# A change to a kernel

A Trainium2 kernel in Tile for eight cores. Each change is traced through the code before it is run; then its result is given, and at the end why.

## The inputs

From the reference program:

~~~python
kernel_name = 'mk_vit_tower_cls_d1_tok_img256_r4_d1f86f'
~~~

The reference program's inputs, by name, type and shape, before any split over the cores:

~~~text
x: bfloat16 [64, 64, 64, 1]
cls_tok: bfloat16 [1, 1, 64]
L0_tok_p_w: bfloat16 [3, 32]
L0_tok_p_b: bfloat16 [32]
L0_tok_fw1: bfloat16 [4, 32, 32, 12, 12, 2]
L0_tok_fw2: bfloat16 [4, 32, 32, 12, 12, 2]
L0_tok_w_w: bfloat16 [4, 32, 32]
L0_tok_w_b: bfloat16 [4, 32]
L0_tok_bn_g: bfloat16 [4, 32]
L0_tok_bn_b: bfloat16 [4, 32]
L0_tok_q_w: bfloat16 [32, 1]
L0_tok_q_b: bfloat16 [1]
L0_attn_kln_weight: bfloat16 [8, 1, 8]
L0_attn_kln_bias: bfloat16 [8, 1, 8]
L0_attn_vln_weight: bfloat16 [8, 1, 8]
L0_attn_vln_bias: bfloat16 [8, 1, 8]
L0_ffn_router_w: bfloat16 [8, 64]
L0_ffn_w1: bfloat16 [8, 64, 64]
L0_ffn_b1: bfloat16 [8, 64]
L0_ffn_w2: bfloat16 [8, 64, 64]
L0_ffn_b2: bfloat16 [8, 64]
~~~

## The kernel

This version passes the check below. Parts that the changes do not touch are left out, as marked.

~~~python
import numpy as np
import concourse.bass as bass
import concourse.tile as tile
from concourse import mybir
F16 = mybir.dt.float16
F32 = mybir.dt.float32
BF = mybir.dt.bfloat16
I32 = mybir.dt.int32
ALU = mybir.AluOpType
AF = mybir.ActivationFunctionType
AX = mybir.AxisListType
MW = 28
NTOT = 64.0 * 4096.0
KORD = [0, 3, 6, 9, 12, 1, 4, 7, 10, 2, 5, 8, 11]
def input_shard_spec():
    return {"x": (("core_a", "core_b", "hbm"), None, None, None)}
class _Pack:
    def __init__(self, dt):
        self.cols, self.at, self.n, self.dt = [], {}, 0, dt
    def add(self, name, a):
        a = np.asarray(a, np.float64)
        full = np.zeros((128, a.shape[1]))
        full[: a.shape[0]] = a
        self.at[name] = (self.n, a.shape[1], a.shape[0])
        self.n += a.shape[1]
        self.cols.append(full)
    def data(self):
        return np.ascontiguousarray(np.concatenate(self.cols, 1).astype(self.dt))
def _tables():
# ... lines 30 to 40 left out
    th = 2 * np.pi * np.outer(n, ky) / 64
# ... lines 42 to 63 left out
    def basis(q, r):
        if r < 4:
            if r < 2:
                a = 2 * np.pi * 3 * q * n / 64
                return (np.cos(a) if r == 1 else -np.sin(a)) / 8
            k = 3 * (q + 1)
        else:
            k = 3 * q + (1 if r < 6 else 2)
        a = 2 * np.pi * k * n / 64
        return (np.cos(a) if r % 2 == 0 else np.sin(a)) / 8
# ... lines 74 to 86 left out
    I = np.eye(128)
    S = np.eye(128, k=32)
# ... lines 89 to 94 left out
    er.add("rep", np.tile(np.eye(32), (1, 4)))
    er.add("m128", 2 * np.kron(np.eye(4), np.ones((32, 32))))
    er.add("mp", np.kron(np.eye(2), np.kron(np.ones((32, 1)), np.eye(2))))
    er.add("rep2", np.tile(np.repeat(np.eye(32), 2, 1), (1, 2)))
    f.add("d32", np.tile(np.eye(32), (4, 1)))
    er.add("ytab", n[None] * np.ones((64, 1)))
    sel = np.zeros((8, 4, 2, 64))
# ... lines 102 to 105 left out
    s.add("dl", np.tile(np.eye(8).reshape(1, 64), (64, 1)))
# ... lines 107 to 109 left out
    er.add("lm", np.tile(np.eye(4), (4, 1)))
    f.add("eps", np.full((128, 1), 1e-5))
    f.add("onerow", np.ones((1, 128)))
    f.add("Sel2", np.tile(2 * np.eye(32), (4, 1)))
# ... lines 114 to 125 left out
    for g_ in range(2):
        m11[g_ * 4 : g_ * 4 + 4, g_] = np.eye(4)
        m11[8:10, g_] = 1 / 63.0
        m11[10, g_] = 1
    f.add("m11", m11.reshape(11, 8))
    U = np.zeros((64, 4))
# ... lines 132 to 134 left out
    for fi, ft in enumerate(feats):
        C = np.stack([c1.T @ ft, s1.T @ ft], 1)
# ... lines 137 to 142 left out
    rows = np.stack([np.tile(n, 64), np.repeat(n, 64), np.ones(4096)])
    return er, h, f, s, Scc, rows
def kernel(tc, ins, outs, dbg=None):
    from contextlib import ExitStack
    with ExitStack() as ctx:
        _body(ctx, tc, ins, outs, dbg)
def _body(ctx, tc, ins, outs, dbg):
# ... lines 150 to 159 left out
    cp = ctx.enter_context(tc.tile_pool(name="const", bufs=1))
    wp = ctx.enter_context(tc.tile_pool(name="wpool", bufs=1))
    vp = ctx.enter_context(tc.tile_pool(name="vpool", bufs=2))
    sp = ctx.enter_context(tc.tile_pool(name="work", bufs=1))
    sm = ctx.enter_context(tc.tile_pool(name="small", bufs=1))
    pt = ctx.enter_context(tc.tile_pool(name="pst", bufs=2, space=bass.MemoryType.PSUM))
    pA = ctx.enter_context(tc.tile_pool(name="psA", bufs=2, space=bass.MemoryType.PSUM))
    pg = ctx.enter_context(tc.tile_pool(name="psg", bufs=3, space=bass.MemoryType.PSUM))
    pG = ctx.enter_context(tc.tile_pool(name="psG", bufs=1, space=bass.MemoryType.PSUM))
    mm = nc.tensor.matmul
    x = ins["x"]
    xT = cp.tile([64, 8, 64], BF, name="xT")
    nc.sync.dma_start(out=xT[:], in_=x[:, :, :, 0].rearrange("b x y -> x b y"))
    et = cp.tile([128, er.n], F16, name="et")
    nc.scalar.dma_start(out=et[:], in_=ed[:, :])
    ht = cp.tile([128, h.n], F16, name="ht")
    def H(nm, rows=None, base=0):
        tb, pk = (et, er) if nm in er.at else (ht, h)
        o, w, r = pk.at[nm]
        return tb[base : base + (rows or r), o : o + w]
    fw = [ins["L0_tok_fw1"], ins["L0_tok_fw2"]]
    raws = []
    def load_raw(l, mid=None, gate=None):
        raw = wp.tile([128, 2, 32, 72], BF, name="raw", bufs=1)
        if gate is not None:
            nc.vector.tensor_copy(raw[0:1, 0, 0, 0:1], gate)
        for sg in range(2):
            for q in range(4):
                k0 = 3 * q if sg == 0 else 9 - 3 * q
                src = fw[sg][l, :, :, k0 : k0 + 3, :, :].rearrange("i o k y r -> i o (k y r)")
                nc.sync.dma_start(out=raw[q * 32 : q * 32 + 32, sg], in_=src)
            if mid is not None and sg == 0:
                mid()
        raws.append(raw)
    Ssb = sp.tile([16, 1728], F16, name="Ssb", tag="Yt")
    nc.scalar.dma_start(out=Ssb[4:16], in_=scd[:, :])
    wst = cp.tile([32, 4, 32], BF, name="wst")
    load_raw(0, lambda: nc.sync.dma_start(out=wst[:], in_=ins["L0_tok_w_w"].rearrange("l c d -> c l d")))
    raw_img = vp.tile([8, 4096], BF, name="vs", bufs=1)
# ... lines 199 to 201 left out
    p4b = cp.tile([4, 32], BF, name="p4b")
    nc.scalar.dma_start(out=p4b[0:3], in_=pw[:, :])
    nc.scalar.dma_start(out=p4b[3:4], in_=pb.rearrange("(o c) -> o c", o=1))
    ft = cp.tile([128, f.n], F32, name="ft")
    nc.sync.dma_start(out=ft[:], in_=fd[:, :])
    def Fc(nm):
        o, w, r = f.at[nm]
        return ft[:r, o : o + w]
    wblk = [wp.tile([128, 72, 128, 2], BF, name=f"wblk{i}") for i in range(2)]
    z0 = wblk[0][:].rearrange("p m o r -> p (m o r)").bitcast(F32)
    nc.vector.memset(z0[:, 1536:3072], 0.0)
    nc.vector.memset(z0[:, 4608:6144], 0.0)
    nc.gpsimd.memset(z0[:, 6144:9216], 0.0)
    nc.gpsimd.memset(z0[:, 3072:4608], 0.0)
    Ysb = sp.tile([128, 3, 8, 64], F16, name="Ysb")
    nc.gpsimd.memset(Ysb[:].rearrange("p j b m -> p (j b m)").bitcast(F32), 0.0)
    img = vp.tile([128, 4096], BF, name="v", bufs=1)
    nc.gpsimd.memset(img[:].bitcast(F32), 0.0)
    nc.gpsimd.tensor_copy(img[0:8].rearrange("p (y x) -> p y x", y=64), raw_img[:].rearrange("p (x y) -> p y x", y=64))
    nc.gpsimd.dma_start(out=img[8:11], in_=rowd[:, :])
    def prep_unit(l, sg, q, eng, j0=0, j1=3):
        wf = wblk[l % 2][:].rearrange("p m o r -> p m (o r)")[:, :, q * 64 : q * 64 + 64]
        rf = raws[l][:].rearrange("p s o m -> p s (o m)")[:, sg]
        if eng == "a":
            return nc.scalar.activation(
                wf[q * 32 : q * 32 + 32, sg * 36 + j0 * 12 : sg * 36 + j1 * 12].rearrange("p m (o r) -> p m o r", r=2),
                rf[q * 32 : q * 32 + 32].rearrange("p (o m r) -> p m o r", o=32, r=2)[:, j0 * 12 : j1 * 12],
                AF.Copy,
            )
        o_ = wf.bitcast(I32)[q * 32 : q * 32 + 32, sg * 36 + j0 * 12 : sg * 36 + j1 * 12]
        i_ = rf.bitcast(I32)[q * 32 : q * 32 + 32].rearrange("p (o m) -> p m o", o=32)[:, j0 * 12 : j1 * 12]
        return (nc.vector if eng == "v" else nc.gpsimd).tensor_copy(o_, i_)
    pus = []
    warm = cp.tile([128, 1], F32, name="warm")
    nc.vector.memset(warm[:], 1.0)
    nc.scalar.activation(warm[:], warm[:], AF.Sqrt)
    Xpad = sp.tile([128, 1744], F16, name="Xpad")
# ... lines 239 to 242 left out
    a0 = pg.tile([128, 8, 13], F32, name="g")
# ... lines 244 to 247 left out
    pwp = pA.tile([32, 4], F32, name="A")
    mm(pwp[:], p4b[:], H("I")[0:4, 0:4], start=True, stop=True)
    A0T = sp.tile([128, 8, 13], F16, name="A0T")
# ... lines 251 to 254 left out
    def xstage(ps, bi, lt):
        F2 = H("F2")
        g = ps[:, bi, :].rearrange("p (g c) -> p g c", g=6)
        mm(g[:, 0], lt(0), F2[:, 0:36], start=True, stop=True)
        mm(g[:, 3], lt(1), F2[:, 36:72], start=True, stop=True)
        mm(g[:, 1:6:4], lt(5), F2, start=True, stop=True)
        return mm(g[:, 2:5:2], lt(9), F2, start=True, stop=True)
    pwT = cp.tile([32, 4], BF, name="pwT")
    nc.vector.tensor_copy(pwT[:], pwp[:])
    lift = cp.tile([16, 4, 32], BF, name="lift")
    liftr = pg.tile([16, 32], F32, name="g")
    mm(liftr[:], H("r4"), p4b[:], start=True, stop=True)
    nc.vector.tensor_tensor(
        out=lift[:], in0=liftr[:].unsqueeze(1).broadcast_to([16, 4, 32]),
        in1=H("lm").unsqueeze(2).broadcast_to([16, 4, 32]), op=ALU.mult,
    )
    for bp in range(4):
        ps = pg.tile([4, 2, 216], F32, name="g")
# ... lines 273 to 275 left out
        o_ = Ssb[0:4, :].rearrange("p (m b) -> p m b", b=8)[:, :, bp * 2 : bp * 2 + 2]
        if bp % 2 == 0:
            nc.scalar.activation(o_, ps[:].rearrange("p b m -> p m b"), AF.Copy)
        else:
            nc.vector.tensor_copy(o_, ps[:].rearrange("p b m -> p m b"))
    Xf = Xall
    pe_ = prep_unit(0, 0, 1, "a", 1)
    with tc.issue_after(pe_.ins):
        for c in range(4):
            ps = pg.tile([128, 432], F32, name="g")
            mm(ps[:], lift[:].rearrange("p g c -> p (g c)"), Ssb[:, c * 432 : c * 432 + 432], start=True, stop=True)
            (nc.scalar.copy if c % 2 else nc.vector.tensor_copy)(Xf[:, c * 432 : c * 432 + 432], ps[:])
    def p4v(ap):
        return ap.rearrange("p (g d t) -> p g d t", g=2, t=2)
    def dvw(ap):
        return ap.unsqueeze(1).unsqueeze(3).broadcast_to([ap.shape[0], 2, 32, 2])
    def mvw(ap):
        return ap.rearrange("p (g t) -> p g t", t=2).unsqueeze(2).broadcast_to([ap.shape[0], 2, 32, 2])
    wstf = wst[:].rearrange("c l d -> c (l d)")
    wrp = pg.tile([128, 2, 128], F32, name="g")
    mm(wrp[:, 0], H("rep")[0:32], wstf, start=True, stop=True)
    mm(wrp[:, 1], H("rep2")[0:32], wstf, start=True, stop=True)
    wst_b = cp.tile([128, 4, 32], BF, name="wst_b")
    nc.vector.tensor_copy(wst_b[:].rearrange("p l d -> p (l d)"), wrp[:, 0])
    wsf = cp.tile([128, 4, 32], F32, name="wsf")
    nc.vector.tensor_copy(wsf[:].rearrange("p l d -> p (l d)"), wrp[:, 1])
    wbs = cp.tile([128, 4, 128], BF, name="wbs")
    wb2 = cp.tile([128, 4, 4, 32], BF, name="wb2")
    wb4 = cp.tile([128, 4, 4, 32], BF, name="wb4")
    m128 = H("m128").rearrange("p (g d) -> p g d", g=4)
    for l in range(1):
        nc.vector.tensor_tensor(
            out=wb2[:, l], in0=wst_b[:, l].unsqueeze(1).broadcast_to([128, 4, 32]), in1=m128, op=ALU.mult
        )
        nc.vector.tensor_scalar(out=wb4[:, l], in0=wb2[:, l], scalar1=2.0, scalar2=None, op0=ALU.mult)
        nc.vector.tensor_tensor(out=p4v(wbs[:, l]), in0=dvw(wsf[:, l]), in1=mvw(H("mp")), op=ALU.mult)
    w0f = cp.tile([128, 4, 32], F32, name="w0f")
# ... lines 313 to 317 left out
    ):
        pu_ = prep_unit(0, sg, q, eng, j0, j1)
        if eng == "v" and sg == 1:
            pus.append(pu_.ins)
    nc.sync.dma_start(out=ht[:], in_=hd[:, :])
    gbrow = cp.tile([128, 2, 4, 32], BF, name="gbrow")
    for i, nm in enumerate(("g", "b")):
        nc.sync.dma_start(
            out=gbrow[:, i].rearrange("p l d -> p (l d)"),
            in_=ins["L0_tok_bn_" + nm].rearrange("(o l) d -> o (l d)", o=1).broadcast_to([128, 128]),
        )
    qrow = cp.tile([128, 32], BF, name="qrow")
    nc.sync.dma_start(out=qrow[:], in_=ins["L0_tok_q_w"].rearrange("d o -> o d").broadcast_to([128, 32]))
    qb = cp.tile([128, 1], BF, name="qb")
    nc.sync.dma_start(out=qb[:], in_=ins["L0_tok_q_b"][:].rearrange("(o d) -> o d", o=1).broadcast_to([128, 1]))
    st = cp.tile([128, s.n], F16, name="st")
    def Sc_(nm):
        o, w, r = s.at[nm]
        return st[:r, o : o + w]
    hT = cp.tile([128, 5, 64], F32, name="hT")
    clsb = cp.tile([128, 64], BF, name="clsb")
    nc.sync.dma_start(out=clsb[:], in_=ins["cls_tok"].rearrange("a b c -> (a b) c").broadcast_to([128, 64]))
    lnp = cp.tile([128, 4, 64], BF, name="lnp")
    for i, nm in enumerate(("kln_weight", "kln_bias", "vln_weight", "vln_bias")):
        nc.sync.dma_start(
            out=lnp[:, i], in_=ins["L0_attn_" + nm].rearrange("h o d -> o (h d)").broadcast_to([128, 64])
        )
    rwT = cp.tile([64, 8], BF, name="rwT")
    nc.sync.dma_start(out=rwT[:], in_=ins["L0_ffn_router_w"].rearrange("e d -> d e"))
    w1 = cp.tile([64, 8, 64], BF, name="w1")
    nc.sync.dma_start(out=w1[:], in_=ins["L0_ffn_w1"].rearrange("e d f -> d e f"))
    w2 = cp.tile([128, 4, 64], BF, name="w2")
    nc.sync.dma_start(out=w2[:], in_=ins["L0_ffn_w2"].rearrange("(p e) f d -> (e f) p d", e=2))
    b1 = cp.tile([128, 4], BF, name="b1")
    nc.sync.dma_start(out=b1[:], in_=ins["L0_ffn_b1"].rearrange("(p e) f -> (e f) p", e=2))
    b1T = cp.tile([4, 128], BF, name="b1T")
    nc.sync.dma_start(out=b1T[:], in_=ins["L0_ffn_b1"].rearrange("(p e) f -> p (e f)", e=2))
    b2 = cp.tile([8, 64], BF, name="b2")
    nc.sync.dma_start(out=b2[:], in_=ins["L0_ffn_b2"][:, :])
    nc.sync.dma_start(out=st[:], in_=sd[:, :])
    _ = wblk[1][:].rearrange("p m o r -> p (m o r)").bitcast(F32)
    for lo, hi in ((1152, 2304), (2304, 4608), (4608, 6912)):
        nc.gpsimd.memset(z1[:, lo:hi], 0.0)
    gw = cp.tile([128, 4, 640], F16, name="gw")
    bT = cp.tile([64, 640], F16, name="bT")
    cT = cp.tile([8, 640], F16, name="cT")
    for t in (gw[:, :, 520:640], bT[:, 520:640], cT[:, 520:640]):
        nc.gpsimd.memset(t, 0.0)
    eng = {"n": 0}
    t_ins = []
    def evac(o_, i_, pat="va"):
        e = pat[eng["n"] % len(pat)]
        eng["n"] += 1
        if e == "v":
            nc.vector.tensor_copy(o_, i_)
        else:
            nc.scalar.activation(o_, i_, AF.Copy)
    def busy(n, after, pool=pt, tag="t", gate=None):
        with tc.issue_after(after):
            ps = pool.tile([128, 512], F32, name=tag)
            if gate is not None:
                gt = sm.tile([128, 1], F16, name="gt", bufs=2)
                nc.gpsimd.tensor_copy(gt[:], gate)
                mm(ps[:, 0:1], H("I"), gt[:], start=True, stop=True)
            for _ in range(n):
                mm(ps[:], H("I"), H("E20"), start=True, stop=True)
    def last_group(v_cur, Zt, wsS, vs, l):
        for h_ in range(2):
            u = pg.tile([128, 256], F32, name="g")
# ... lines 387 to 400 left out
    def u_loop(l, v_cur, Zt, wsS, vs_old, zscale, late):
        vs = vs_old if vs_old is not None else vp.tile([128, 32, 256], F16, name="vs", bufs=1)
        ATsb = sp.tile([128, 2, 2, 13, 64], F16, name="ATsb", tag="ATsb")
        G = pG.tile([128, 128], F32, name="G")
        Asb = [vp.tile([128, 13, 2, 64], F16, name=f"Asb{bg}", bufs=1) for bg in range(2)]
        aps = {}
        def f1g(yg):
            c = yg // 4
            if yg % 4 == 0:
                for bg in range(2):
                    aps[bg] = pA.tile([128, 8, 52], F32, name="A")
            def gm(bg, h_):
                vb = vs[:, yg * 2 + h_, bg * 128 : bg * 128 + 128]
                return mm(
                    G[:], vb, vb, start=yg == 0 and bg == 0 and h_ == 0,
                    stop=yg == 15 and bg == 1 and h_ == 1,
                )
            for bg in range(2):
# ... lines 419 to 423 left out
                if yg % 4 == 3:
# ... lines 425 to 428 left out
                    else:
                        nc.scalar.activation(o_, i_, AF.Copy)
            if yg == 15:
                with tc.issue_after(f_mm.ins):
                    for k in range(4):
                        g_mm = gm(k // 2, k % 2)
            return g_mm.ins
        for yg in range(16):
            if yg == 15:
# ... lines 438 to 440 left out
            u = pg.tile([128, 2, 256], F32, name="g")
# ... lines 442 to 455 left out
            if yg % 2 == 0:
                r_ = nc.scalar.activation(o_, i_, AF.Relu)
            else:
                nc.vector.tensor_scalar(out=o_, in0=i_, scalar1=0.0, scalar2=None, op0=ALU.max)
            if yg == 0 and late:
                with tc.issue_after(r_.ins):
                    nc.scalar.activation(late[2][0], late[2][1], AF.Copy)
            if yg in (1, 3, 5):
                zscale(yg * 2 + 2, 4)
# ... lines 465 to 471 left out
        for bg in range(2):
            for n_, (k0, k1) in enumerate(((0, 8), (8, 13)) if bg == 0 else ((0, 6), (6, 10), (10, 13))):
                if bg == 0:
                    tp = pt.tile([128, 8, 128], F16, name="t")
                elif n_ < 2:
                    tp = pA.tile([128, 8, 128], F16, name="A")
                else:
                    tp = pt.tile([128, 8, 128], F16, name="t")
                for i in range(k1 - k0):
                    nc.tensor.transpose(tp[:, i, :], Asb[bg][:, k0 + i].rearrange("p s y -> p (s y)"), H("I"))
                o_ = ATsb[:, bg, :, k0:k1].rearrange("p g k m -> p k g m")
                i_ = tp[:, 0 : k1 - k0].rearrange("p k (g m) -> p k g m", g=2)
                if n_ % 2 == 0:
                    nc.vector.tensor_copy(o_, i_)
                else:
                    nc.scalar.activation(o_, i_, AF.Copy)
        for bg in range(2):
            for bp in range(2):
                if bg == 1 and bp == 1:
                    ps = pA.tile([128, 2, 216], F32, name="A")
                else:
                    ps = pg.tile([128, 2, 216], F32, name="g")
# ... lines 494 to 500 left out
        v_new = vp.tile([128, 2, 4096], F16, name="v", bufs=1)
        with tc.issue_after(x_mm.ins):
            to_channels(vs, v_new, [(0, 0)], "v")
        return vs, G, v_new
    def to_channels(vs, v, parts, engs, late=None, wide=False, n0=0):
        for n_, ((c, bg), e) in enumerate(zip(parts, engs), n0):
            if wide and n_ % 2:
                tp = pg.tile([128, 8, 128], F16, name="g")
            else:
                tp = pt.tile([128, 8, 128], F16, name="t")
            for i in range(8):
                t_ = nc.tensor.transpose(tp[:, i, :], vs[:, c * 8 + i, bg * 128 : bg * 128 + 128], H("I"))
            t_ins.append(t_.ins)
            o_, i_ = v[:, bg, c * 1024 : c * 1024 + 1024], tp[:].rearrange("p i f -> p (i f)")
            if late is not None:
                late.append((o_, i_))
            elif e == "a":
                nc.scalar.activation(o_, i_, AF.Copy)
            else:
                nc.vector.tensor_copy(o_, i_)
    v_cur = img
    G = None
    for l in range(4):
        W = wblk[l % 2]
        Yt = sp.tile([128, 12, 128], F16, name="Yt", tag="Yt")
        rp = pG.tile([1, 64], F32, name="G", tag="G")
        T3 = sm.tile([128, 3], F32, name="T3")
        def mix(j):
            yp = pg.tile([128, 512], F32, name="g")
# ... lines 530 to 549 left out
        def tpose(j):
            tp = pt.tile([128, 8, 128], F16, name="t")
            for bp in range(4):
                nc.tensor.transpose(
                    tp[:, bp, :], Ysb[:, j, bp * 2 : bp * 2 + 2, :].rearrange("p b m -> p (b m)"), H("I")
                )
            if j == 1:
                nc.vector.tensor_copy(Yt[:, j * 4 : j * 4 + 4], tp[:, 0:4])
            else:
                nc.scalar.activation(Yt[:, j * 4 : j * 4 + 4], tp[:, 0:4], AF.Copy)
        def stat(j):
            V = pA.tile([128, 2, 12, 2, 8], F32, name="A")
# ... lines 562 to 576 left out
            jv = sm.tile([128, 48, 8], F16, name="jv")
# ... lines 578 to 580 left out
            )
            return v_mm.ins, j_.ins
        if l < 3:
            Zsb = sp.tile([128, 16, 4, 32, 2], F16, name="Zsb")
            Zt = sp.tile([128, 16, 4, 32, 2], F16, name="Zt")
            zf, ztf = (t[:].rearrange("p g b r t -> p g b (r t)").bitcast(F32) for t in (Zsb, Zt))
        def zstep(b):
            zp = pg.tile([128, 512], F32, name="g")
# ... lines 589 to 598 left out
            else:
                nc.scalar.activation(o_, i_, AF.Copy)
            if b % 2 and b < 7:
                zturn(b)
            return z_mm.ins
        ones_ = []
        def zturn(b):
            if True:
                ones_.append(nc.gpsimd.memset(Zsb[0:32, :, b // 2, 0:4, :], 1.0))
                zt_ = nc.vector.transpose(ztf[:, :, b // 2, :], zf[:, :, b // 2, :])
            return zt_.ins
        def gram(j1_):
            nonlocal_kk = []
            hp = pg.tile([128, 32], F32, name="g")
            PP = sm.tile([128, 32], F32, name="PP")
            if l == 0:
                mm(hp[0:4], Gf[:], Pf[:], start=True, stop=True)
                with tc.issue_after(j1_):
                    nc.vector.tensor_tensor(out=PP[0:4], in0=hp[0:4], in1=Pf[:], op=ALU.mult)
                nonlocal_kk.append(4)
            else:
                Gm = sm.tile([128, 128], F32, name="Gm")
                nc.vector.tensor_tensor(out=p4v(Gm[:]), in0=p4v(G[:]), in1=mvw(H("mp")), op=ALU.mult)
                mm(hp[:], Gm[:], wsf[:, l], start=True, stop=True)
                with tc.issue_after(j1_):
                    nc.vector.tensor_tensor(out=PP[:], in0=hp[:], in1=wsf[:, l], op=ALU.mult)
                nonlocal_kk.append(128)
            return PP, nonlocal_kk[0]
        mix(0)
        mix(1)
# ... lines 629 to 635 left out
        if l == 0:
            with tc.issue_after(pus[0]), tc.issue_after(pus[1]), tc.issue_after(pus[2]), tc.issue_after(pus[3]), tc.issue_after(v0):
                pw11 = cp.tile([32, 11], BF, name="pw11")
                nc.vector.tensor_copy(pw11[:, 0:8], pwT[:, 0:1].broadcast_to([32, 8]))
                nc.vector.tensor_copy(pw11[:, 8:11], pwT[:, 1:4])
                p11 = pA.tile([11, 32], F32, name="A")
                mm(p11[:], pw11[:], wst_b[0:32, 0, :], start=True, stop=True)
                lsk = cp.tile([128, 2, 128], F16, name="lsk")
                nc.vector.memset(lsk[:], 0.0)
                p4 = pg.tile([4, 32], F32, name="g")
                mm(p4[:], pwT[:], wst_b[0:32, 0, :], start=True, stop=True)
                Pf = cp.tile([4, 32], F32, name="Pf")
                nc.vector.tensor_copy(Pf[:], p4[:])
                T4 = cp.tile([64, 4], F32, name="T4")
                T4z = cp.tile([64, 4], F32, name="T4z")
                jk = sp.tile([64, 512], F32, name="jk", tag="ATsb")
# ... lines 652 to 656 left out
                nc.vector.scalar_tensor_tensor(
                    out=jk[:].rearrange("p (b y) -> p b y", b=8), in0=xT[:], scalar=1.0 / 63, in1=H("ytab").unsqueeze(1).broadcast_to([64, 8, 64]), op0=ALU.mult, op1=ALU.mult, accum_out=T4[:, 2:3]
                )
                nc.vector.tensor_reduce(out=T4[:, 3:4], in_=xTf, axis=AX.X, op=ALU.add)
                nc.vector.tensor_tensor(out=T4[:, 1:2], in0=T4[:, 3:4], in1=Fc("xcol"), op=ALU.mult)
                nc.vector.tensor_copy(T4z[:, 1:4], T4[:, 1:4])
                g4 = pg.tile([4, 4], F32, name="g")
                mm(g4[:], Fc("U"), T4[:], start=True, stop=False)
                mm(g4[:], T4z[:], Fc("U"), start=False, stop=True)
                Gf = cp.tile([4, 4], F32, name="Gf")
# ... lines 667 to 673 left out
        yd = sm.tile([128, 2], F32, name="yd")
# ... lines 675 to 683 left out
        with tc.high_priority(offset=400):
            rp_mm = mm(rp[:, 0:32], T3[:, 2:3], Fc("Sel2"), start=False, stop=True)
            mine = sm.tile([1, 64], F32, name="mine")
# ... lines 687 to 708 left out
        every = sm.tile([8, 64], F32, name="every")
# ... lines 710 to 716 left out
        with tc.high_priority(offset=400):
            cb = pA.tile([128, 64], F32, name="A")
            cb_mm = mm(cb[:], Fc("rnb"), every[:], start=True, stop=True)
            mean = cb[:, 32:64]
            rs = sm.tile([128, 32], F32, name="rs")
            me_ = sm.tile([128, 32], F32, name="me_")
# ... lines 723 to 725 left out
            if l < 3:
                with tc.issue_after(rsub.ins):
                    z7 = zturn(7)
            rsq = nc.scalar.activation(rs[:], rs[:], AF.Sqrt, bias=Fc("eps"))
            nc.vector.reciprocal(rs[:], rs[:])
        if l == 0:
            load_raw(1, gate=me_[0:1, 0:1])
        if l == 3:
            with tc.issue_after(rsq.ins):
                for k in (0, 3):
                    nc.scalar.activation(late[k][0], late[k][1], AF.Copy)
            with tc.issue_after(rsub.ins):
                nc.vector.tensor_copy(late[1][0], late[1][1])
# ... lines 739 to 742 left out
        if l:
# ... lines 744 to 746 left out
            with tc.issue_after(rsq.ins):
                for o_, i_ in late[:2]:
                    nc.scalar.activation(o_, i_, AF.Copy)
        with tc.high_priority(offset=400):
            sX = sm.tile([128, 32, 2], F16, name="sX")
            def d2(ap):
                return ap.unsqueeze(2).broadcast_to([ap.shape[0], 32, 2])
            nc.vector.tensor_tensor(out=sX[:], in0=d2(rs[:]), in1=d2(gbrow[:, 0, l]), op=ALU.mult)
            mb = sm.tile([4, 32], F32, name="mb")
            mb_ = nc.vector.tensor_tensor(out=mb[:], in0=mean[0:4], in1=sX[0:4, :, 0], op=ALU.mult)
            with tc.issue_after(mb_.ins):
                wsS = sm.tile([128, 2, 128], F16, name="wsS")
                sSf = sX[:].rearrange("p d t -> p (d t)")
                if l == 0:
                    nc.vector.tensor_tensor(
                        out=wsS[:].rearrange("p b (g m) -> p (b g) m", g=2),
                        in1=sSf.unsqueeze(1).broadcast_to([128, 4, 64]),
                        in0=lsk[:].rearrange("p b (g m) -> p (b g) m", g=2), op=ALU.mult,
                    )
                else:
                    nc.vector.tensor_tensor(
                        out=wsS[:, 0].rearrange("p (g m) -> p g m", g=2),
                        in1=sSf.unsqueeze(1).broadcast_to([128, 2, 64]),
                        in0=wbs[:, l].rearrange("p (g m) -> p g m", g=2), op=ALU.mult,
                    )
            sx_ = nc.vector.tensor_tensor(out=sX[0:4], in0=d2(gbrow[0:4, 1, l]), in1=d2(mb[:]), op=ALU.subtract)
        with tc.issue_after(ones_[-1].ins):
            if l == 0:
                nc.gpsimd.memset(z1[:, 6912:9216], 0.0)
            elif l == 1:
                nc.gpsimd.memset(z0[:, 0:1536], 0.0)
            for u, (sg, q) in enumerate([(a, b) for a in range(2) for b in range(4)]):
                pp_ = prep_unit(l + 1, sg, q, "p")
        sXf = sX[:].rearrange("p d t -> p (d t)")
        def zscale(g0, gn, Zt=Zt, sXf=sXf):
            z_ = Zt[:, g0 : g0 + gn].rearrange("p g b o t -> p (g b) (o t)")
            nc.vector.tensor_tensor(out=z_, in0=z_, in1=sXf.unsqueeze(1).broadcast_to([128, gn * 4, 64]), op=ALU.mult)
        zscale(0, 2)
        zscale(2, 2)
# ... lines 786 to 789 left out
        if l == 0:
          with tc.issue_after(pp_.ins):
            for m_ in range(1, 4):
                nc.gpsimd.tensor_tensor(
                    out=wb2[:, m_], in0=wst_b[:, m_].unsqueeze(1).broadcast_to([128, 4, 32]), in1=m128, op=ALU.mult
                )
                nc.gpsimd.tensor_scalar(out=wb4[:, m_], in0=wb2[:, m_], scalar1=2.0, scalar2=None, op0=ALU.mult)
                nc.gpsimd.tensor_tensor(out=p4v(wbs[:, m_]), in0=dvw(wsf[:, m_]), in1=mvw(H("mp")), op=ALU.mult)
            gq = cp.tile([128, 32], F32, name="gq")
            nc.gpsimd.tensor_tensor(out=gq[:], in0=gbrow[:, 0, 3], in1=qrow[:], op=ALU.mult)
            gqd = cp.tile([128, 32], F32, name="gqd")
            nc.gpsimd.tensor_tensor(out=gqd[:], in0=gq[:], in1=Fc("d32"), op=ALU.mult)
            wgq = cp.tile([128, 32], F32, name="wgq")
            nc.gpsimd.tensor_tensor(out=wgq[:], in0=gq[:], in1=wsf[:, 3], op=ALU.mult)
          with tc.issue_after(sx_.ins):
            bq = cp.tile([128, 32], F32, name="bq")
            c0 = cp.tile([128, 1], F32, name="c0")
# ... lines 807 to 813 left out
    jq = sm.tile([128, 32], F32, name="jq")
    acol = sm.tile([128, 3], F32, name="acol")
# ... lines 816 to 818 left out
    Aq = sm.tile([128, 4], F16, name="Aq")
    nc.vector.tensor_scalar(out=Aq[:], in0=H("m4"), scalar1=acol[:, 0:1], scalar2=None, op0=ALU.mult)
    jw = sm.tile([128, 32], F32, name="jw")
# ... lines 822 to 824 left out
    wa = sm.tile([128, 4], F16, name="wa")
# ... lines 826 to 832 left out
    ac = sm.tile([128, 1], F32, name="ac")
    nc.vector.tensor_tensor(out=ac[:], in0=c0[:], in1=acol[:, 2:3], op=ALU.subtract)
    yq = pg.tile([48, 3, 8, 4], F32, name="g")
# ... lines 836 to 838 left out
    Yp = sm.tile([48, 3, 32], F16, name="Yp")
    nc.vector.tensor_copy(Yp[:].rearrange("p j m -> p (j m)"), yq[:].rearrange("p j b q -> p (j b q)"))
    hps = [pA.tile([128, 4, 32], F32, name="A") for _ in range(2)]
    zq = pg.tile([128, 128], F32, name="g")
# ... lines 843 to 851 left out
    Zq = sm.tile([128, 2, 64], F16, name="Zq")
    nc.vector.tensor_copy(Zq[:].rearrange("p r y -> p (r y)"), zq[:])
    B3 = Sc_("B3").rearrange("p (r b x) -> p r b x", r=2, b=8)
    for b in range(8):
        for r2 in range(2):
# ... lines 857 to 861 left out
    busy(7, b3_mm.ins, pg, "g")
    nc.gpsimd.tensor_copy(hT[:, 4], clsb[:])
    for bg in range(2):
        hv = hps[bg][:].rearrange("p (g t) y -> p g t y", t=2)
        for y2 in range(2):
            for t in range(2):
# ... lines 868 to 870 left out
                if bg == 0:
                    nc.scalar.activation(o_, i_, AF.Identity, bias=a_)
                else:
                    nc.vector.tensor_scalar(out=o_, in0=i_, scalar1=a_, scalar2=None, op0=ALU.add)
    if dbg is not None:
        dbg("hT", hT)
    def bc(ap, n):
        return ap.unsqueeze(2).broadcast_to([128, ap.shape[1], n])
    h40 = hT[:].rearrange("p k (h d) -> p (k h) d", d=8)
    mh = sm.tile([128, 40], F32, name="mh")
    nc.vector.tensor_reduce(out=mh[:], in_=h40, axis=AX.X, op=ALU.add)
    dd = sp.tile([128, 40, 8], F32, name="dd", tag="lnd")
# ... lines 883 to 885 left out
    d2 = sp.tile([128, 40, 8], F32, name="d2", tag="lnq")
    nc.scalar.activation(d2[:], dd[:], AF.Square)
    mh5 = mh[:].rearrange("p (k h) -> p k h", h=8)
    mu = sm.tile([128, 5], F32, name="mu")
    nc.vector.tensor_reduce(out=mu[:], in_=mh5, axis=AX.X, op=ALU.add)
    busy(4, b3_mm.ins, pg, "g", gate=mu[:, 0:1])
    me = sm.tile([128, 5, 8], F32, name="me")
# ... lines 893 to 896 left out
    qv = sm.tile([128, 40], F32, name="qv")
    nc.vector.tensor_reduce(out=qv[:], in_=d2[:], axis=AX.X, op=ALU.add)
    sv = sm.tile([128, 40], F32, name="sv")
    nc.scalar.activation(sv[:], qv[:], AF.Sqrt, scale=1.0 / 7)
    nc.vector.scalar_tensor_tensor(
        out=me[:], in0=me[:], scalar=0.125, in1=qv[:].rearrange("p (k h) -> p k h", h=8), op0=ALU.mult, op1=ALU.add
    )
    rt = sm.tile([128, 5], F32, name="rt")
    nc.vector.tensor_reduce(out=rt[:], in_=me[:], axis=AX.X, op=ALU.add)
    nc.scalar.activation(rt[:], rt[:], AF.Sqrt, scale=1.0 / 64, bias=Fc("eps"))
    busy(3, b3_mm.ins, pg, "g", gate=rt[:, 0:1])
    fa = sm.tile([128, 5, 8], F32, name="fa")
    nc.vector.scalar_tensor_tensor(
        out=fa[:], in0=bc(rt[:], 8), scalar=1e-5, in1=sv[:].rearrange("p (k h) -> p k h", h=8), op0=ALU.mult, op1=ALU.add
    )
    nc.vector.reciprocal(fa[:], fa[:])
    nh = sp.tile([128, 5, 64], F16, name="nh")
    nc.vector.tensor_tensor(
# ... lines 915 to 917 left out
    r1 = sm.tile([128, 5], F32, name="r1")
    nc.vector.reciprocal(r1[:], rt[:])
    nmr = sm.tile([128, 5], F32, name="nmr")
    nc.vector.scalar_tensor_tensor(out=nmr[:], in0=mu[:], scalar=-1.0 / 64, in1=r1[:], op0=ALU.mult, op1=ALU.mult)
    kt = sp.tile([128, 5, 64], F16, name="kvh0")
    vt = sp.tile([128, 5, 64], F16, name="kvh1")
    for i, t in ((0, kt), (2, vt)):
        nc.vector.tensor_tensor(out=t[:], in0=nh[:], in1=lnp[:, i].unsqueeze(1).broadcast_to([128, 5, 64]), op=ALU.mult)
    for i, t in ((1, kt), (3, vt)):
        nc.vector.tensor_tensor(out=t[:], in0=t[:], in1=lnp[:, i].unsqueeze(1).broadcast_to([128, 5, 64]), op=ALU.add)
    xah = sp.tile([128, 5, 64], F16, name="xah")
    for i in range(5):
        if i < 3:
            nc.scalar.activation(xah[:, i], hT[:, i], AF.Identity, scale=r1[:, i : i + 1], bias=nmr[:, i : i + 1])
        else:
            nc.gpsimd.tensor_scalar(
                out=xah[:, i], in0=hT[:, i], scalar1=r1[:, i : i + 1], scalar2=nmr[:, i : i + 1],
                op0=ALU.mult, op1=ALU.add,
            )
    hx = sp.tile([128, 5, 64], F32, name="hx")
    nc.gpsimd.tensor_tensor(out=hx[:], in0=hT[:], in1=xah[:], op=ALU.add)
    def transposeT(src, name):
        tp = pt.tile([64, 5, 128], F16, name="t")
        for i in range(5):
            t_ = nc.tensor.transpose(tp[:, i, :], src[:, i, :], H("I"))
        t_ins.append(t_.ins)
        r = sp.tile([64, 5, 128], F16, name=name)
        nc.scalar.activation(r[:], tp[:], AF.Copy)
        return r
    xaT = transposeT(xah, "xaT")
    KV = sp.tile([64, 8, 64], F16, name="KV")
    kvps = [pA.tile([64, 4, 64], F32, name="A") for _ in range(2)]
# ... lines 950 to 957 left out
    qm = sp.tile([64, 8, 8], F16, name="qm")
    for i in range(2):
        nc.vector.tensor_tensor(
            out=KV[:, i::2, :], in0=kvps[i][:], in1=Fc("kvm").unsqueeze(1).broadcast_to([64, 4, 64]), op=ALU.mult
        )
    nc.vector.tensor_tensor(
        out=qm[:].rearrange("p a b -> p (a b)"), in0=Sc_("dl"), in1=xaT[:, 4, 0:1].broadcast_to([64, 64]), op=ALU.mult
    )
    op_ = pg.tile([128, 5, 64], F32, name="g")
# ... lines 967 to 969 left out
    opc = pg.tile([8, 64], F32, name="g")
# ... lines 971 to 973 left out
    h2 = sp.tile([128, 5, 64], F32, name="h2")
    nc.gpsimd.memset(h2[:, 4], 0.0)
    nc.vector.tensor_tensor(out=h2[:, 0:4], in0=hx[:, 0:4], in1=op_[:, 0:4], op=ALU.add)
    nc.vector.tensor_tensor(out=h2[0:8, 4], in0=hx[0:8, 4], in1=opc[:], op=ALU.add)
    if dbg is not None:
        dbg("h2", h2)
    def p65(t):
        return t[:, 0:520].rearrange("p (b n) -> p b n", n=65)
    bs = sm.tile([128, 5, 6], F32, name="bs")
    bm = sm.tile([128, 5, 2], F32, name="bm")
    for i in range(5):
        nc.vector.bn_stats(out=bs[:, i, :], in_=h2[:, i, :])
    for i in range(5):
        nc.vector.bn_aggr(out=bm[:, i, :], in_=bs[:, i, :])
    busy(3, opc_mm.ins, pg, "g", gate=bm[:, 0, 0:1])
    r2_ = sm.tile([128, 5], F32, name="r2_")
    nc.scalar.activation(r2_[:], bm[:, :, 1], AF.Sqrt, bias=Fc("eps"))
    dummy = sm.tile([128, 1], F32, name="dummy")
    nc.scalar.activation(dummy[:], r2_[:, 0:1], AF.Exp)
    r3 = sm.tile([128, 5], F32, name="r3")
    nc.vector.reciprocal(r3[:], r2_[:])
    tnh = sp.tile([128, 5, 64], F16, name="tnh")
    for i in range(5):
        (nc.vector if i < 4 else nc.gpsimd).tensor_scalar(
            out=tnh[:, i], in0=h2[:, i], scalar1=bm[:, i, 0:1], scalar2=r3[:, i : i + 1],
            op0=ALU.subtract, op1=ALU.mult,
        )
    base = sp.tile([128, 5, 64], F16, name="base")
    nc.vector.tensor_tensor(out=base[:], in0=h2[:], in1=tnh[:], op=ALU.add)
    tp = pt.tile([64, 5, 128], F16, name="t")
    for i in range(5):
        tn_ = nc.tensor.transpose(tp[:, i, :], tnh[:, i, :], H("I"))
    btp = pt.tile([64, 5, 128], F16, name="t")
    busy(1, tn_.ins, pg, "g")
    with tc.issue_after(tn_.ins):
        for i in range(5):
            nc.tensor.transpose(btp[:, i, :], base[:, i, :], H("I"))
    nc.scalar.activation(p65(bT)[:, :, 1:65], btp[:, 0:4].rearrange("p k (t x) -> p (k t) x", t=2), AF.Copy)
    nc.scalar.activation(p65(bT)[:, :, 0], btp[:, 4, 0:8], AF.Copy)
    tT = sp.tile([64, 5, 128], F16, name="tT")
    nc.vector.tensor_copy(tT[:], tp[:])
    fo = pG.tile([128, 5, 64], F32, name="G")
    def tok(ap, i):
        return ap[:, i:640:5]
    I64 = H("I")[0:64, 0:64]
    lg = pg.tile([128, 5, 8], F32, name="g")
    for i in range(5):
        lg_ = mm(lg[:, i, :], tT[:, i, :], rwT[:], start=True, stop=True)
    mx = sm.tile([128, 5, 8], F32, name="mx")
    for i in range(5):
        nc.vector.max(out=mx[:, i, :], in_=lg[:, i, :])
    ee = sm.tile([128, 5, 8], F32, name="ee")
    nc.vector.tensor_tensor(out=ee[:], in0=lg[:], in1=mx[:, :, 0:1].broadcast_to([128, 5, 8]), op=ALU.subtract)
    ee_ = nc.scalar.activation(ee[:], ee[:], AF.Exp)
    mk = sm.tile([128, 5, 8], F32, name="mk")
    nc.vector.tensor_tensor(out=mk[:], in0=lg[:], in1=mx[:, :, 1:2].broadcast_to([128, 5, 8]), op=ALU.is_ge)
    b1f = sm.tile([128, 4], F32, name="b1f")
    nc.vector.scalar_tensor_tensor(
        out=b1f[:], in0=ee[:, 0, 0:4], scalar=0.0, in1=b1[:], op0=ALU.mult, op1=ALU.add
    )
    nc.vector.tensor_tensor(out=mk[:], in0=mk[:], in1=ee[:], op=ALU.mult)
    ss = sm.tile([128, 5], F32, name="ss")
    nc.vector.tensor_reduce(out=ss[:], in_=ee[:], axis=AX.X, op=ALU.add)
    s2_ = sm.tile([128, 5], F32, name="s2_")
    nc.vector.tensor_reduce(out=s2_[:], in_=mk[:], axis=AX.X, op=ALU.add)
    nc.vector.scalar_tensor_tensor(out=s2_[:], in0=ss[:], scalar=1e-12, in1=s2_[:], op0=ALU.mult, op1=ALU.max)
    nc.vector.reciprocal(s2_[:], s2_[:])
    cmb = sm.tile([128, 5, 8], F16, name="cmb")
    nc.vector.tensor_tensor(out=cmb[:], in0=mk[:], in1=s2_[:].unsqueeze(2).broadcast_to([128, 5, 8]), op=ALU.mult)
    tTf = tT[:].rearrange("p k t -> p (k t)")
    hhs = []
    gcl = pA.tile([128, 4, 8], F32, name="A")
    for p in range(4):
        w1p = w1[:, 2 * p : 2 * p + 2, :].rearrange("d e f -> d (e f)")
        hh = pg.tile([128, 512], F32, name="g") if p < 3 else pA.tile([128, 512], F32, name="A")
        mm(hh[:], w1p, tTf[:, 0:512], start=True, stop=True)
        hhs.append(hh)
    for p in range(4):
        w1p = w1[:, 2 * p : 2 * p + 2, :].rearrange("d e f -> d (e f)")
        mm(gcl[:, p, :], w1p, tTf[:, 512:520], start=p == 0, stop=False)
    mm(gcl[:].rearrange("p a b -> p (a b)"), b1T[:], Sc_("i4"), start=False, stop=True)
    for i in range(5):
        i_mm = mm(fo[:, i, :], tok(bT[:], i), I64, start=i == 0, stop=False)
    gls = []
    for p in range(4):
        gl = sp.tile([128, 512], F16, name=f"gl{p}", tag=f"gl{p}")
        nc.scalar.activation(gl[:], hhs[p][:], AF.Gelu, bias=b1f[:, p : p + 1])
        gls.append(gl)
    glc = sp.tile([128, 4, 8], F16, name="glc")
    with tc.issue_after(ee_.ins):
        nc.scalar.activation(glc[:], gcl[:], AF.Gelu)
    ctp = pt.tile([8, 5, 128], F16, name="t")
    for i in range(5):
        c_mm = nc.tensor.transpose(ctp[:, i, :], cmb[:, i, :], H("I"))
    nc.vector.tensor_copy(p65(cT)[:, :, 1:65], ctp[:, 0:4].rearrange("p k (t x) -> p (k t) x", t=2))
    nc.vector.tensor_copy(p65(cT)[:, :, 0], ctp[:, 4, 0:8])
    sel = Sc_("sel")
    cbs = {}
    for p in (0, 2, 1, 3):
        if p == 0:
            cbp = pt.tile([128, 8, 64], F32, name="t")
        else:
            cbp = pg.tile([128, 8, 64], F32, name="g")
        cb_ = mm(cbp[:], sel[:, p * 128 : p * 128 + 128], p65(cT)[:, :, 1:65], start=True, stop=True)
        cbs[p] = cbp
        if p == 0:
            gcc = pt.tile([128, 4, 8], F32, name="t")
            for k in range(4):
                mm(gcc[:, k, :], sel[:, k * 128 : k * 128 + 128], p65(cT)[:, :, 0], start=k == 0, stop=k == 3)
    for p in range(4):
        o_, g_ = p65(gw[:, p])[:, :, 1:65], gls[p][:].rearrange("p (b x) -> p b x", b=8)
        if p < 2:
            nc.vector.tensor_tensor(out=o_, in0=g_, in1=cbs[p][:], op=ALU.mult)
            if p == 0:
              with tc.issue_after(ee_.ins):
                nc.vector.tensor_tensor(out=gw[:, :, 0:520].rearrange("p a (b n) -> p a b n", n=65)[:, :, :, 0], in0=glc[:], in1=gcc[:], op=ALU.mult)
        else:
            cs = sp.tile([128, 8, 64], F16, name=f"cs{p}")
            nc.scalar.activation(cs[:], cbs[p][:], AF.Copy)
            nc.vector.tensor_tensor(out=o_, in0=g_, in1=cs[:], op=ALU.mult)
    with tc.issue_after(cb_.ins):
        for i in range(5):
            mm(fo[:, i, :], tok(cT[:], i), b2[:], start=False, stop=False)
    for p in range(4):
        for i in range(5):
            mm(fo[:, i, :], tok(gw[:, p], i), w2[:, p, :], start=False, stop=p == 3 and i == 4)
    res = sp.tile([104, 320], BF, name="res")
    nc.vector.tensor_copy(res[:], fo[0:104].rearrange("p i d -> p (i d)"))
    ev = sp.tile([104, 8, 320], BF, name="ev", tag="Zt")
    with tc.collective(replica_groups=[list(range(8))], shared_outs=[ev[:]], sems=1) as cc:
        (recv,) = cc.sems
        cc.remote_dma_broadcast_einops(ev[:], res[:], remote_sem=recv, repeat="R p f -> S p R f")
        cc.wait_inc(recv, 16, acquire=[ev[:]])
    ov = out.rearrange("m n d -> (m n d)").rearrange("(r p f) -> p r f", r=8, p=104)
    nc.sync.dma_start(out=ov[:, 0:4], in_=ev[:, 0:4])
    nc.scalar.dma_start(out=ov[:, 4:8], in_=ev[:, 4:8])
~~~

## The check

Each version is built for the chip and then run in the instruction-level simulator with its race detector on. The run must end, and the outputs must be finite and agree with the reference within bounds. A version can fail by a data race, a semaphore race, a deadlock, NaN or inf, wrong values, a read of memory that it has not written, or a refusal by the build. The simulator fills memory that was never written with NaN and refuses most reads of bytes that still belong to an earlier tile. Tile gives a tile its slot at its first write; tiles of one tag take their slots in the order in which the code first writes them, while other ready work may be reordered; a deadlock over slots is found when the kernel is built.

## Change 1, to the kernel above

~~~diff
--- before.py
+++ after.py
@@ -989,7 +989,7 @@
     r2_ = sm.tile([128, 5], F32, name="r2_")
     nc.scalar.activation(r2_[:], bm[:, :, 1], AF.Sqrt, bias=Fc("eps"))
     dummy = sm.tile([128, 1], F32, name="dummy")
-    nc.scalar.activation(dummy[:], r2_[:, 0:1], AF.Exp)
+    nc.scalar.activation(dummy[:], r2_[:, 0:1], AF.Gelu)
     r3 = sm.tile([128, 5], F32, name="r3")
     nc.vector.reciprocal(r3[:], r2_[:])
     tnh = sp.tile([128, 5, 64], F16, name="tnh")
@@ -999,7 +999,9 @@
             op0=ALU.subtract, op1=ALU.mult,
         )
     base = sp.tile([128, 5, 64], F16, name="base")
-    nc.vector.tensor_tensor(out=base[:], in0=h2[:], in1=tnh[:], op=ALU.add)
+    nc.gpsimd.tensor_tensor(out=base[:], in0=h2[:], in1=tnh[:], op=ALU.add)
+    b1f = sm.tile([128, 4], F32, name="b1f")
+    nc.gpsimd.tensor_copy(b1f[:], b1[:])
     tp = pt.tile([64, 5, 128], F16, name="t")
     for i in range(5):
         tn_ = nc.tensor.transpose(tp[:, i, :], tnh[:, i, :], H("I"))
@@ -1024,13 +1026,12 @@
         nc.vector.max(out=mx[:, i, :], in_=lg[:, i, :])
     ee = sm.tile([128, 5, 8], F32, name="ee")
     nc.vector.tensor_tensor(out=ee[:], in0=lg[:], in1=mx[:, :, 0:1].broadcast_to([128, 5, 8]), op=ALU.subtract)
-    ee_ = nc.scalar.activation(ee[:], ee[:], AF.Exp)
+    th = sm.tile([128, 5, 8], F32, name="th")
+    ee_ = nc.scalar.activation(th[:], ee[:], AF.Tanh, scale=0.5)
     mk = sm.tile([128, 5, 8], F32, name="mk")
     nc.vector.tensor_tensor(out=mk[:], in0=lg[:], in1=mx[:, :, 1:2].broadcast_to([128, 5, 8]), op=ALU.is_ge)
-    b1f = sm.tile([128, 4], F32, name="b1f")
-    nc.vector.scalar_tensor_tensor(
-        out=b1f[:], in0=ee[:, 0, 0:4], scalar=0.0, in1=b1[:], op0=ALU.mult, op1=ALU.add
-    )
+    nc.vector.tensor_scalar(out=ee[:], in0=th[:], scalar1=-1.0, scalar2=1.0, op0=ALU.mult, op1=ALU.add)
+    nc.vector.scalar_tensor_tensor(out=ee[:], in0=th[:], scalar=1.0, in1=ee[:], op0=ALU.add, op1=ALU.divide)
     nc.vector.tensor_tensor(out=mk[:], in0=mk[:], in1=ee[:], op=ALU.mult)
     ss = sm.tile([128, 5], F32, name="ss")
     nc.vector.tensor_reduce(out=ss[:], in_=ee[:], axis=AX.X, op=ALU.add)
@@ -1042,10 +1043,10 @@
     nc.vector.tensor_tensor(out=cmb[:], in0=mk[:], in1=s2_[:].unsqueeze(2).broadcast_to([128, 5, 8]), op=ALU.mult)
     tTf = tT[:].rearrange("p k t -> p (k t)")
     hhs = []
-    gcl = pA.tile([128, 4, 8], F32, name="A")
+    gcl = pt.tile([128, 4, 8], F32, name="t")
     for p in range(4):
         w1p = w1[:, 2 * p : 2 * p + 2, :].rearrange("d e f -> d (e f)")
-        hh = pg.tile([128, 512], F32, name="g") if p < 3 else pA.tile([128, 512], F32, name="A")
+        hh = pg.tile([128, 512], F32, name="g") if p < 2 else pA.tile([128, 512], F32, name="A")
         mm(hh[:], w1p, tTf[:, 0:512], start=True, stop=True)
         hhs.append(hh)
     for p in range(4):
@@ -1055,46 +1056,49 @@
     for i in range(5):
         i_mm = mm(fo[:, i, :], tok(bT[:], i), I64, start=i == 0, stop=False)
     gls = []
-    for p in range(4):
-        gl = sp.tile([128, 512], F16, name=f"gl{p}", tag=f"gl{p}")
-        nc.scalar.activation(gl[:], hhs[p][:], AF.Gelu, bias=b1f[:, p : p + 1])
-        gls.append(gl)
     glc = sp.tile([128, 4, 8], F16, name="glc")
     with tc.issue_after(ee_.ins):
-        nc.scalar.activation(glc[:], gcl[:], AF.Gelu)
-    ctp = pt.tile([8, 5, 128], F16, name="t")
-    for i in range(5):
-        c_mm = nc.tensor.transpose(ctp[:, i, :], cmb[:, i, :], H("I"))
-    nc.vector.tensor_copy(p65(cT)[:, :, 1:65], ctp[:, 0:4].rearrange("p k (t x) -> p (k t) x", t=2))
-    nc.vector.tensor_copy(p65(cT)[:, :, 0], ctp[:, 4, 0:8])
-    sel = Sc_("sel")
+        for p in range(4):
+            gl = sp.tile([128, 512], F16, name=f"gl{p}", tag=f"gl{p}")
+            nc.scalar.activation(gl[:], hhs[p][:], AF.Gelu, bias=b1f[:, p : p + 1])
+            gls.append(gl)
+            if p == 1:
+                nc.scalar.activation(glc[:], gcl[:], AF.Gelu)
     cbs = {}
+    def cexp(i, p):
+        return cmb[:, i, 2 * p : 2 * p + 2].unsqueeze(2).broadcast_to([128, 2, 64])
     for p in (0, 2, 1, 3):
-        if p == 0:
-            cbp = pt.tile([128, 8, 64], F32, name="t")
+        if p == 3:
+            cbp = pA.tile([128, 512], F32, name="A")
         else:
-            cbp = pg.tile([128, 8, 64], F32, name="g")
-        cb_ = mm(cbp[:], sel[:, p * 128 : p * 128 + 128], p65(cT)[:, :, 1:65], start=True, stop=True)
+            cbp = pg.tile([128, 512], F32, name="g")
+        for i in range(4):
+            cb_ = mm(cbp[:, i * 128 : i * 128 + 128], cexp(i, p), H("I"), start=i == 0, stop=i == 3)
         cbs[p] = cbp
-        if p == 0:
+        if p == 2:
+            ctp = pt.tile([8, 5, 128], F16, name="t")
             gcc = pt.tile([128, 4, 8], F32, name="t")
             for k in range(4):
-                mm(gcc[:, k, :], sel[:, k * 128 : k * 128 + 128], p65(cT)[:, :, 0], start=k == 0, stop=k == 3)
-    for p in range(4):
+                mm(gcc[:, k, :], cexp(4, k), H("I")[:, 0:8], start=k == 0, stop=k == 3)
+    with tc.issue_after(cb_.ins):
+        for i in range(5):
+            nc.tensor.transpose(ctp[:, i, :], cmb[:, i, :], H("I"))
+    for p in (0, 2, 1, 3):
         o_, g_ = p65(gw[:, p])[:, :, 1:65], gls[p][:].rearrange("p (b x) -> p b x", b=8)
-        if p < 2:
-            nc.vector.tensor_tensor(out=o_, in0=g_, in1=cbs[p][:], op=ALU.mult)
-            if p == 0:
-              with tc.issue_after(ee_.ins):
-                nc.vector.tensor_tensor(out=gw[:, :, 0:520].rearrange("p a (b n) -> p a b n", n=65)[:, :, :, 0], in0=glc[:], in1=gcc[:], op=ALU.mult)
+        c_ = cbs[p][:].rearrange("p (b x) -> p b x", b=8)
+        if p == 0:
+            nc.vector.tensor_tensor(out=o_, in0=g_, in1=c_, op=ALU.mult)
+            nc.vector.tensor_tensor(out=gw[:, :, 0:520].rearrange("p a (b n) -> p a b n", n=65)[:, :, :, 0], in0=glc[:], in1=gcc[:], op=ALU.mult)
         else:
             cs = sp.tile([128, 8, 64], F16, name=f"cs{p}")
-            nc.scalar.activation(cs[:], cbs[p][:], AF.Copy)
+            nc.scalar.activation(cs[:], c_, AF.Copy)
             nc.vector.tensor_tensor(out=o_, in0=g_, in1=cs[:], op=ALU.mult)
-    with tc.issue_after(cb_.ins):
-        for i in range(5):
-            mm(fo[:, i, :], tok(cT[:], i), b2[:], start=False, stop=False)
-    for p in range(4):
+    nc.scalar.activation(p65(cT)[:, :, 1:65], ctp[:, 0:4].rearrange("p k (t x) -> p (k t) x", t=2), AF.Copy)
+    nc.scalar.activation(p65(cT)[:, :, 0], ctp[:, 4, 0:8], AF.Copy)
+    for p in (0, 2, 1, 3):
+        if p == 3:
+            for i in range(5):
+                mm(fo[:, i, :], tok(cT[:], i), b2[:], start=False, stop=False)
         for i in range(5):
             mm(fo[:, i, :], tok(gw[:, p], i), w2[:, p, :], start=False, stop=p == 3 and i == 4)
     res = sp.tile([104, 320], BF, name="res")
~~~

### Trace

1. The hunks in order.
   - `dummy`: function Exp becomes Gelu.
   - `base`: the add moves to gpsimd. `b1f` becomes a gpsimd copy of `b1`, placed earlier.
   - Router: new tile `th` [128,5,8] F32. Exp becomes Tanh with scale 0.5, then two vector instructions rebuild `ee`.
   - `gcl` moves from tag "A" to tag "t". `hh` for p = 2 moves from "g" to "A".
   - The gelus sit under `issue_after(ee_.ins)`, with `glc` after p = 1.
   - `cbp` is built by four matmuls on `cexp(i, p)` instead of one on `sel` and `cT`; p = 0 moves to "g" and p = 3 to "A". `gcc` is built from `cexp(4, k)`. The `ctp` transposes come after.
   - The products run in order 0, 2, 1, 3, with a new tile `cs1`. The `cT` copies move to ScalarE. The `fo` groups are reordered, with `b2` before p = 3.

2. `dummy` and `b1f`. `dummy` is read by nobody; its input `r2_` is written one instruction earlier. `b1f` takes `b1`, a bf16 SBUF tile loaded by DMA long before, and both operands are in SBUF, which GpSimd reaches. The old `b1f` carried a zero multiple of `ee` and so held the gelus behind Exp; `with tc.issue_after(ee_.ins)` now does that. `base` reads `h2` (F32) and `tnh` (F16), both SBUF, and its reader, the `btp` transposes, is tracked by Tile.

3. Does the router arithmetic still give exp? With x = lg − max ≤ 0, `th` = tanh(x/2). The tensor_scalar gives `ee` = −th + 1. The next line computes (th + 1.0) divided by `ee`, that is (1+tanh(x/2))/(1−tanh(x/2)) = e^x. At x = 0: 1/1 = 1. At x = −4: th = −0.9640, 0.0360/1.9640 = 0.0183, as wanted. The divisor lies in [1, 2], so no division by zero. Near th = −1 the absolute error is around 1e-7, harmless for weights rounded to F16.

4. Are the buffers in that chain safe? Tanh reads `ee`; the tensor_scalar then overwrites `ee` after reading `th`, which makes it wait for Tanh. The divide reads and writes `ee` at equal addresses, element by element. The mask `mk` is multiplied by `ee` only afterwards, and `ss` reads the same new `ee`. Both inputs of the divide start at partition 0. The Trainium skill does not say whether scalar_tensor_tensor takes a divide as op1; it does describe a hardware DIVIDE in the vector ALU. That remains a small residual risk.

5. `cexp(i, p)` as stationary operand. `cmb[:, i, 2p:2p+2]` is [128,2], unsqueezed to [128,2,1] and broadcast to [128,2,64]: 128 columns, steps 1 and 0, F16, partitions from dim 0 only. The matmul computes lhsT.T @ rhs, so with `H("I")` the result at row e·64+f, column n is `cmb[n, i, 2p+e]`. The Trainium skill's TensorE page lists a column step from −1,023 to 1,024 for fast weight load, and 0 falls inside. Output [128,128] F32 is 512 bytes; four of them fill 2048 bytes, exactly one bank.

6. Does the layout agree with the consumer? Old: `p65(cT)[:, :, 1:65]` took `ctp[:, 0:4]` as (k t) x with t = 2, so column b·64+x is token k·128+t·64+x. New: column i·128+n, and `c_` views it as "(b x)" with b = 8. Token k = 1, n = 70 sits at 198 in both, b = 3, x = 6. Experts: `b1` is laid out "(p e) f -> (e f) p", so row e·64+f of pair p is expert 2p+e, equal to `cexp`. The filling of `sel` is left out, but this match with `w1p` and `b1` needs no help from it.

7. Flags within `cbp`. i = 0 has start, which clears the bank's bits over all four quadrants; i = 1, 2, 3 write disjoint columns whose bits are clear, so they overwrite. That is the PSUM page's rule. `gcc`: k = 0 starts, k = 1..3 write other 8-column pieces. Its rhs `H("I")[:, 0:8]` selects tokens 0..7 of chunk 4, the cls rows, matching old `ctp[:, 4, 0:8]`.

8. Could rows 8..127 of chunk 4 bring NaN times zero into `gcc`? `nc.gpsimd.memset(h2[:, 4], 0.0)` zeroes them; `bn` variance 0 plus eps gives a finite `r3`, so `tnh` = 0, logits 0, `ee` = 1, and `s2_` positive. `cmb` is finite on all 128 rows.

9. Slots of "t" (2). First writes: `tp`, `btp`, `gcl`, `gcc`, `ctp`. `tile()` for `ctp` precedes `gcc`, but its first write is in the transposes under `issue_after(cb_.ins)`, after `gcc`'s. `gcl` needs `tp` freed by the `tT` copy; `gcc` needs `btp` freed by the two `bT` copies; `ctp` needs `gcl` freed by `glc`. `glc` waits for `ee_` and the `gcl` matmuls, and may queue on ScalarE behind gelu 0 and gelu 1. None of these waits on `cbp` or `ctp`.

10. Slots of "g" (3) and "A" (2). "g": `lg`, `hh0`, `hh1`, then `cbp0`, `cbp2`, `cbp1`. `cbp0` needs `lg` done: readers are `max`, the subtraction and `is_ge`, all before `cmb`. `cbp2` needs gelu 0, `cbp1` needs gelu 1. "A": `kvps` twice, freed by the `KV` products; `hh2`, `hh3`; then `cbp3` after gelu 2. Is there a circle across queues? TensorE order cb0, cb2, gcc, cb1, cb3, ctp waits on gelus 0, 1, 2 and `glc`; the gelus wait on `hh`, `b1f`, `ee_` and `gcl`, all produced by instructions written earlier. ScalarE's later cs2, cs1, cs3 and `cT` copies wait on those TensorE results only. The circle does not form.

11. `gcl`: p = 0 starts, p = 1..3 fill their own columns, then `b1T` accumulates over all 32 with bits set. Same quadrants, since M = 128.

12. `gw` and `fo`. p = 0 reads `c_` from PSUM as its single PSUM input; p = 2, 1, 3 go through `cs`. The cls column write spans all four pairs at column 0 of each 65, apart from columns 1..64. `cs1` adds 1 KiB and `th` 160 bytes per partition, small growth. `fo`: start comes with `bT`, i = 0; the order then is 0, 2, 1, `b2`, 3, and `stop=p == 3 and i == 4` is the final matmul. `cT` copies are written before the `b2` loop in code order, and the tail 520:640 of `cT`, `bT` and `gw` was zeroed early.

13. Removed names: `sel` and `c_mm` have no later printed use; `cb_` is defined in the new loop before `issue_after(cb_.ins)`. That leaves no dangling reference.

14. Weighing: no certain fault turned up. The riskiest new access is the broadcast `cexp` stationary operand, closed as to values by `start=i == 0` with `H("I")` and the matching "(b x)" view. The next risk is the builder refusing the divide or the three-dimensional stationary pattern. The forecast is that the check should be passed.

Verdict before the run: it passes the check (chance of passing: 83 in 100).

### Result

The version was refused by the build.

~~~text
AssertionError: matmul: the stationary operand (lhsT) lowers to [[40, 128], [1, 2], [0, 64]], which must be a [K, M] pattern with exactly one free dimension (got 3 dims including the partition dim); slice or rearrange lhsT so its free dims merge (the compiler back end: "RHS AP can only have one free dimension")
~~~

## Trying a fix

The message rejects the pattern [[40, 128], [1, 2], [0, 64]] as `lhsT`. It belongs to `cexp`: `cmb` holds 5*8 = 40 elements per partition on 128 partitions, `[1, 2]` is the expert pair `2 * p : 2 * p + 2`, and `[0, 64]` is the broadcast. Steps 1 and 0 cannot merge, so 128 columns are spread over two free dimensions where a stationary operand may have one. The line `return cmb[:, i, 2 * p : 2 * p + 2].unsqueeze(2).broadcast_to([128, 2, 64])` sets it off, for both `cbp` and `gcc`. A repair can supply those 128 columns at one step. Writing the repeated weights to SBUF once mends both users and keeps the four-matmul scheme. The tag "Zsb", whose 8192-byte slot has no printed use after the layer loop, holds the 5120 bytes.

~~~diff
--- before.py
+++ after.py
@@ -1042,4 +1042,6 @@
     cmb = sm.tile([128, 5, 8], F16, name="cmb")
     nc.vector.tensor_tensor(out=cmb[:], in0=mk[:], in1=s2_[:].unsqueeze(2).broadcast_to([128, 5, 8]), op=ALU.mult)
+    cmbx = sp.tile([128, 40, 64], F16, name="cmbx", tag="Zsb")
+    nc.vector.tensor_copy(cmbx[:], cmb[:].rearrange("p i e -> p (i e)").unsqueeze(2).broadcast_to([128, 40, 64]))
     tTf = tT[:].rearrange("p k t -> p (k t)")
     hhs = []
@@ -1067,5 +1069,5 @@
     cbs = {}
     def cexp(i, p):
-        return cmb[:, i, 2 * p : 2 * p + 2].unsqueeze(2).broadcast_to([128, 2, 64])
+        return cmbx[:, i * 8 + 2 * p : i * 8 + 2 * p + 2, :].rearrange("p e f -> p (e f)")
     for p in (0, 2, 1, 3):
         if p == 3:
~~~

Each slice of `cmbx` now spans two adjacent runs of 64, which merge into one free dimension of 128 columns at step 1, with column e*64+f still expert 2p+e. The shared "Zsb" slot adds no space, and the copy depends only on `cmb`, so no new circle of waits arises. What remains is what the refusal hid: `ALU.divide` as op1, the extra 1 KiB of `cs1`, and the reordered slots of "t". Those weigh lightly against a pass. Chance of passing: 84 in 100.

The patched version stopped with an error in the simulator.

~~~text
concourse.bass_interp.WorkerFailure: Worker process crashed during simulation: 1 (exit code 1), 2 (exit code 1), 3 (exit code 1), 4 (exit code 1), 5 (exit code 1), 6 (exit code 1), 7 (exit code 1), 8 (exit code 1)
Worker 1 raised NotImplementedError: DVE TensorScalarPtr wait:S[DVE_88]>=246 out=[dt.float32@ee_3260_set:[[40, 128], [1, 40]]] in=[dt.float32@th_3262_set:[[40, 128], [1, 40]], 1, dt.float32@ee_3260_set:[[40, 128], [1, 40]]] op0=AluOpType.add reverse0=False op1=AluOpType.divide reverse1=False apply_transpose=False is_tensor_scalar_addr=False is_scalar_tensor_tensor=True is_tensor_tensor_scan=False negate_second_output=False  update:S[DVE_88]++1 layer=timed_kernel: divide has no VectorE implementation on trn2 (neuron-cc rejects it); use GpSimd
(The other workers' errors are in this exception's `raised`, and on stderr.)
~~~

### A second try, on top of the first

The first fault is gone: the build accepted the `cmbx` slices, and the run now shows a second one that the refusal had hidden. The message names a TensorScalarPtr on the DVE that takes `th`, the scalar 1 and `ee`, each tensor 40 elements wide, with op0 add and op1 divide, and says that divide has no VectorE implementation on trn2. That is the rebuilding line of change 1, `scalar=1.0, in1=ee[:], op0=ALU.add, op1=ALU.divide`. A repair can supply (1 + th)/(1 - th) from operations that VectorE has. `nc.vector.reciprocal`, already used in place on `s2_`, gives 1/(1 - th), and a product completes it. Moving the instruction to GpSimd, as the message proposes, would rest on that engine taking the three-operand form, which no printed line shows. No other printed line uses divide.

~~~diff
--- before.py
+++ after.py
@@ -1032,5 +1032,6 @@
     nc.vector.tensor_tensor(out=mk[:], in0=lg[:], in1=mx[:, :, 1:2].broadcast_to([128, 5, 8]), op=ALU.is_ge)
     nc.vector.tensor_scalar(out=ee[:], in0=th[:], scalar1=-1.0, scalar2=1.0, op0=ALU.mult, op1=ALU.add)
-    nc.vector.scalar_tensor_tensor(out=ee[:], in0=th[:], scalar=1.0, in1=ee[:], op0=ALU.add, op1=ALU.divide)
+    nc.vector.reciprocal(ee[:], ee[:])
+    nc.vector.scalar_tensor_tensor(out=ee[:], in0=th[:], scalar=1.0, in1=ee[:], op0=ALU.add, op1=ALU.mult)
     nc.vector.tensor_tensor(out=mk[:], in0=mk[:], in1=ee[:], op=ALU.mult)
     ss = sm.tile([128, 5], F32, name="ss")
~~~

The divisor 1 - th lies between 1 and 2, so its reciprocal is finite and between 0.5 and 1; at th = 0 the product is 1, and at th = -1 it is 0, as before. Add followed by mult is an ordinary pair for this instruction. The extra rounding is far below F16. The simulator had not yet reached the `cbp` products and the reordered `fo` sums, so a fault there could still show, though the layout and slot order hold on reading. Chance of passing: 90 in 100.

The patched version passed the check.

The run confirms the build's acceptance of `cmbx` and correct outputs with the reciprocal and product; nothing was run on a chip. The patch cures both faults for the check and adds no needless wait, but puts a VectorE copy before the `cbp` matmuls and adds one VectorE instruction. In the first forecast, "the copy depends only on `cmb`" is false: its first write also waits for the last use of `Zsb`.

## Why change 1 failed

The rule for the first fault is the build's: the stationary operand may have one free dimension. The dims `[1, 2]` and `[0, 64]` could merge only if the outer step equalled the inner step times the inner count; here 64 times 0 is 0, not 1. Before the change, the combine weights were spread by `sel`, whose slice of 128 adjacent columns has one free dimension.

The rule for the second fault came from the simulator: VectorE on trn2 has no divide as an elementwise operation. The build had let it through, and the refusal of the matmul hid it until the first patch. Before the change, Exp gave `ee` directly and `nc.vector.reciprocal` served the normalisation, so no line needed a divide.

On a chip. The build refuses this version, so no program exists and nothing reaches a chip.

The trace in hindsight. Step 5 went wrong. It counted "128 columns, steps 1 and 0" and checked column step, partitions and bank size, but took two free dims as one run of columns. It also stretched the skill's range of column steps, which speaks of one step between columns, over a pattern with two. The code hinted at the limit: `w1p` is flattened with "d e f -> d (e f)" and `lift` with "p g c -> p (g c)" before serving as lhsT, while the moving operand `p65(cT)[:, :, 1:65]` stays unflattened. Step 14 named a refusal of "the three-dimensional stationary pattern" as a risk but did not settle it.

Step 4 called the divide "a small residual risk", leaning on the hardware DIVIDE in the vector ALU. The Trainium skill's VectorE page names that operation as a part of `Reciprocal`, which is no evidence for a divide as op1.

To carry over. When a matmul's stationary operand becomes a broadcast view, write out its step and count pairs and check that all free dims merge into one; a step-1 dim over a step-0 repeat does not. When a vector instruction takes an operation that no passing line uses on that engine, find out whether the engine has it; on VectorE of trn2 a divide must be rewritten, for example as a reciprocal and a product.
